# A change to a kernel

A Trainium2 kernel in raw Bass. Each change is traced through the code before it is run; then its result is given, and at the end why.

## The inputs

From the reference program:

~~~python
kernel_name = 'mk_flamingo_gated_d1_seqx_r4_f62d6f'
~~~

The reference program's inputs, by name, type and shape:

~~~text
x: float32 [16, 100, 512]
ctx_2048: float32 [16, 361, 512]
mask_BxS2_bf1: bool [16, 361]
g_xattn: float32 [1]
g_ffn: float32 [1]
L0_xattn_Wq: float32 [512, 512]
L0_xattn_Wk: float32 [512, 128]
L0_xattn_Wv: float32 [512, 128]
L0_xattn_Wo: float32 [512, 512]
L0_ffn_w_gate: float32 [2048, 512]
L0_ffn_w_up: float32 [2048, 512]
L0_ffn_w_down: float32 [512, 2048]
L0_ffn_ln_weight: float32 [2048]
~~~

## The kernel

This version passes the check below. Parts that the changes do not touch are left out, as marked.

~~~python
from contextlib import ExitStack
import concourse.bass as bass
from concourse import mybir
F32 = mybir.dt.float32
F32R = mybir.dt.float32r
BF16 = mybir.dt.bfloat16
U8 = mybir.dt.uint8
U16 = mybir.dt.uint16
ALU = mybir.AluOpType
ACT = mybir.ActivationFunctionType
AX_X = mybir.AxisListType.X
P = 128
B, SQ, D = 16, 100, 512
# ... lines 14 to 16 left out
G, HPG, DH = 4, 4, 32
H = G * HPG
HQ = HPG * SQ
# ... lines 20 to 24 left out
T = B * SQ
NT, TAIL = T // P, T % P
KT = 121
KT_AT = [0, 120, 240]
KT_USED = [120, 120, 121]
UNITS = len(KT_AT) * G
PAIRS = H // 2
ROWS_S = 3 * DH + 5
ROWS = ROWS_S + 2
XG = 4
WCH = 3 * C
QCH = 1024
QN = WCH * F // QCH
MASKED = float(2 ** 100)
ROUND = float(1.5 * 2 ** 23)
MIDDLE = 2 ** 14
LN_EPS, Q_EPS, RMS_EPS = 1e-5, 1e-5, 1e-6
ABS_EARLY = 5
ABS_AT = {2: 5, 4: 6, 6: 7, 8: 8, 10: 9, 12: 10, 14: 11}
SCORES_AT = {8 + i: (i // 4, 2 * (i % 4)) for i in range(8)}
# ... lines 45 to 63 stand in the diff
    def at(offset, name, shape, dt):
        return nc.alloc_sbuf_tensor_at(name, shape, dt, offset=offset)
    def size(shape, dt):
        n = 2 if dt == BF16 else 4
        for s in shape[1:]:
            n *= s
        return (n + 31) // 32 * 32
    def new(name, shape, dt):
        t = at(place[0], name, shape, dt)
        place[0] += size(shape, dt)
        return t
    def over(start, *specs):
        got = []
        for name, shape, dt in specs:
            got.append(at(start, name, shape, dt))
            start += size(shape, dt)
        return got, start
    ident = new("ident", [P, P], F32)
    small = new("small", [P, 224], F32)
# ... lines 83 to 87 left out
    o_t = new("o_t", [P, HPG, T], F32)
# ... lines 89 to 101 left out
    (qs_late, ks_late), r_wo = over(r_c, ("qs_late", [ROWS, G, HQ], F32R), ("ks_late", [ROWS, G, SKP], F32R))
    qs = [qs_late if i == LATE_SLOT else new(f"qs{i}", [ROWS, G, HQ], F32R) for i in range(SLOTS)]
    ks = [ks_late if i == LATE_SLOT else new(f"ks{i}", [ROWS, G, SKP], F32R) for i in range(SLOTS)]
    r_p = place[0]
    p_t = new("p_t", [KT, UNITS, HQ], F32)
# ... lines 107 to 109 left out
    (wq_f, wq_h, wq_l, xh1, abs_a0, abs_a1), e = over(
        r_w, ("wq_f", [P, C, D], F32), ("wq_h", [P, C, D], F32R), ("wq_l", [P, C, D], F32R),
        ("xh1", [P, C, HQ], F32R), ("abs_a0", [P, F], F32), ("abs_a1", [P, F], F32))
# ... lines 113 to 115 left out
    qhl, e = over(r_o, *((f"qhl{i}", [P, XG, 2, HQ], F32R) for i in range(2)))
    assert e <= r_v
    abs_b = [over(r_o + i * size([P, XG, 2, HQ], F32R), (f"abs_b{i}", [P, F], F32))[0][0] for i in range(2)]
    abs_bufs = [abs_a0, abs_a1, *abs_b]
    (xl0, xl1, xt0), e = over(r_v, ("xl0", [P, C, HQ], F32R), ("xl1", [P, C, HQ], F32R), ("xt0", [SQ, XG, D], F32))
    assert e <= r_c
    (xh0, xt1), r_x = over(r_p, ("xh0", [P, C, HQ], F32R), ("xt1", [SQ, XG, D], F32))
# ... lines 123 to 125 left out
    nm_q = new("nm_q", [SQ, 2 * H], F32R)
    nm_t = new("nm_t", [2 * H, SQ], F32R)
    row_max = [new(f"row_max{i}", [SQ, H], F32) for i in range(2)]
    inv_sum = new("inv_sum", [P, HQ], F32)
    sum_kept = new("sum_kept", [P, HQ], F32)
    log_sum = new("log_sum", [P, HQ], F32)
    assert place[0] <= nc.sbuf_usable_end
    end_all = place[0]
    (aq_f,), e = over(r_x, ("aq_f", [ROWS, G, HQ], F32))
# ... lines 135 to 138 left out
    (wo_f, wo_h, wo_l), e = over(
        r_wo, ("wo_f", [P, HPG, D], F32), ("wo_h", [P, HPG, D], F32R), ("wo_l", [P, HPG, D], F32R))
    assert e <= r_i
    (oh, ol), e = over(r_wo, ("oh", [P, HPG, P], F32R), ("ol", [P, HPG, P], F32R))
# ... lines 143 to 179 left out
    q_scratch = nc.dram_tensor("q_scratch", [B, 2, P, HQ], F32, kind="Internal").ap()
# ... lines 181 to 184 left out
    with ctx:
# ... lines 186 to 189 left out
        bank = [psum(f"bank{i}", [P, 512]) for i in range(4)]
        wide = [psum(f"wide{i}", [P, 2, 512]) for i in range(2)]
        bank4 = [wide[0][:, 0, :], wide[0][:, 1, :], wide[1][:, 0, :], wide[1][:, 1, :]]
# ... lines 193 to 195 left out
        wo_in = sem("wo_in")
# ... lines 197 to 225 left out
        s_done, s_maxed = sem("s_done"), sem("s_maxed")
        nm_split, nm_turned, nm_ready, nm_in = sem("nm_split"), sem("nm_turned"), sem("nm_ready"), sem("nm_in")
# ... lines 228 to 230 left out
        o_copied = sem("o_copied")
# ... lines 232 to 239 left out
        xd_ready, scale_step, scales_ready, c_ready = sem("xd_ready"), sem("scale_step"), sem("scales_ready"), sem("c_ready")
        ident_set = sem("ident_set")
        xq_rounded, first_turned, first_ready = sem("xq_rounded"), sem("first_turned"), sem("first_ready")
        x_whole, xq_turned = sem("x_whole"), sem("xq_turned")
        gu_done, silu_done, h_done = sem("gu_done"), sem("silu_done"), sem("h_done")
        sq_done, z_done, zmax_done = sem("sq_done"), sem("z_done"), sem("zmax_done")
        rms_step, rms_sum_set, rms_var_set, rms_set = sem("rms_step"), sem("rms_sum_set"), sem("rms_var_set"), sem("rms_set")
        qs_ready, dq_ready = sem("qs_ready"), sem("dq_ready")
        x1_kept = sem("x1_kept")
        y_rounded = sem("y_rounded")
        y_whole = [sem(f"y_whole{n}") for n in range(2)]
        y_turned = [sem(f"y_turned{n}") for n in range(2)]
        down_done, out_ready = sem("down_done"), sem("out_ready")
        out_stored = [sem(f"out_stored{i}") for i in range(2)]
        def pairs_loop(eng, first, count, step):
            with eng.Fori(0, count // 2) as i:
                for j in range(2):
                    step(i * 2 + (first + j), (first + j) % 2, i + (first + j) // 2)
        def abs_buffer(n):
            return n % 2 if n < ABS_EARLY else 2 + (n - ABS_EARLY) % 2
        def abs_count(n):
            return (n if n < ABS_EARLY else n - ABS_EARLY) // 2 + 1
        def qk_count(b):
            return 96 * (b // SLOTS + 1)
        def ffn_steps(eng, step):
            for t in range(3):
                step(t, t % 2, t // 2)
            pairs_loop(eng, 3, 6, step)
            for t, rows in ((9, (P, P, P)), (10, (P, P, TAIL)), (11, (P, P, 0))):
                step(t, t % 2, t // 2, *rows)
        block = ctx.enter_context(nc.Block())
        @block.sync
        def _(sp):
            def load_x(s):
                if s >= 2:
                    sp.wait_ge(xt_done, (s - 1) * C)
                sp.dma_start(xt[s % 2][:, :, :], x[s * XG:(s + 1) * XG].rearrange("b q d -> q b d")).then_inc(x_in[s % 2], 16)
            for k in range(XG):
                sp.dma_start(xt[0][:, k, :], x[k]).then_inc(x_first[k], 16)
            for dst, src in ((ident[:, :], eye), (gate_in, gates.rearrange("(a n) -> a n", a=1).broadcast_to([P, 2])),
                             (aq_f[96:101, :, :], alibi_q), (ak_f[96:103, :, :], alibi_k), (mask_u[:, :], mask)):
                sp.dma_start(dst, src).then_inc(const_in, 16)
            sp.dma_start(wq_f[:, :, :], wq).then_inc(wq_in, 16)
            load_x(1)
# ... lines 284 to 290 left out
            def store_q(s):
                sp.wait_ge(qh_ready, (s + 1) * HPG)
                sp.wait_ge(ql_ready, (s + 1) * HPG)
# ... lines 294 to 307 left out
            def store_max(b):
                sp.wait_ge(nm_ready, b + 1)
                for part in range(2):
                    sp.dma_start(qs[b % SLOTS][ROWS_S + part:ROWS_S + part + 1, :, :].bitcast(F32).rearrange("p g (h q) -> p (g h) q", h=HPG),
                                 nm_t[H * part:H * part + H, :].bitcast(F32)).then_inc(nm_in, 16)
# ... lines 313 to 325 left out
            for b in range(B):
                if b + CT_BUFS < B:
                    load_ct(b + CT_BUFS)
                if b in QK_STEPS:
                    i = QK_STEPS[b]
                    if i == 0:
                        sp.wait_ge(mask_stored, 16)
                        sp.wait_ge(alibi_set, 6)
                        for k in range(2):
                            sp.wait_ge(q_stored[k], 16 * (B // 2))
                    sp.wait_ge(kl_ready, i + 1)
                    load_qk(i)
            def attention_step(b):
                if b == 1:
                    store_max(0)
                    sp.wait_ge(kl_ready, B)
                    load_qk(LATE_SLOT)
                elif b > 2:
                    store_max(b - 1)
# ... lines 345 to 352 stand in the diff
                for r in range(0, P, rows):
                    sp.dma_start(xb[par][r:r + rows, :], x_rows[bass.ds(t * P, rows)]).then_inc(xb_in[par], 16)
            for b in range(1, B + 1):
                attention_step(b)
                if b == 14:
                    sp.wait_ge(pv_done, 36)
                    load_xb(0, 0)
                    load_xb(1, 1)
            sp.wait_ge(quant_done, QN)
            sp.dma_start(lnw[:, :], ln_w.rearrange("(a n) -> a n", a=1).broadcast_to([P, F])).then_inc(lnw_in, 16)
            def store_out(t, par, rows=P):
                sp.wait_ge(out_ready, t + 1)
                sp.dma_start(out_rows[bass.ds(t * P, rows)], ob[par][0:rows, :]).then_inc(out_stored[par], 16)
            def turn_y(t, rows=P):
                if not (isinstance(t, int) and t == 0):
                    sp.wait_ge(down_done, t)
                for n in range(2):
                    sp.wait_ge(y_whole[n], t + 1)
                    sp.dma_start_transpose(yq[:, 8 * n:8 * n + 8, 0:rows],
# ... lines 372 to 401 left out
        def _(pool):
            def passed():
                pool.sem_inc(pool_passed, 1)
            def x_rstd(s, par, turn):
                pool.wait_ge(mv_done, (s + 1) * XG)
                passed()
                nc.gpsimd.tensor_scalar(var_eps[par][0:SQ, :], mv[par][0:SQ, 1:2 * XG:2], LN_EPS, None, ALU.add).then_inc(var_set, 1)
                pool.wait_ge(var_set, s + 1)
                nc.gpsimd.tensor_tensor(rstd[par][0:SQ, :], var_eps[par][0:SQ, :],
                                        minus_half[0:SQ, :].broadcast_to([SQ, XG]), ALU.pow).then_inc(rstd_set, 1)
# ... lines 412 to 449 left out
            def o_low(t, rows=P):
                pool.wait_ge(oh_ready, t + 1)
                for r in range(0, P, rows):
                    op = nc.gpsimd.tensor_tensor(ol[:, :, r:r + rows], o_t[:, :, bass.ds(t * P, rows)], oh[:, :, r:r + rows].bitcast(F32),
# ... lines 454 to 475 left out
            def keep_x1(t, par, turn, rows=P):
                pool.wait_ge(x1_ready, t + 1)
                if not (isinstance(t, int) and t < 2):
                    pool.wait_ge(out_stored[par], turn * 16)
                passed()
                nc.gpsimd.tensor_copy(ob[par][0:rows, :], x1[par][0:rows, :]).then_inc(x1_kept, 1)
            def ffn_step(t, par, turn, rows=P, ahead=P, ahead2=P):
# ... lines 483 to 494 left out
                keep_x1(t, par, turn, rows)
# ... lines 496 to 509 left out
        def _(act):
            def copy_high(dst, src, scale=1.0):
                return nc.scalar.activation(dst, src, ACT.Identity, scale=scale)
            def x_high(s):
                for c in range(C):
                    act.wait_ge(xt_done, s * C + (c + 1))
                    if c == 0 and s > 1:
                        act.wait_ge(q_done, (s - 1) * HPG)
                    copy_high(xh[s % 2][:, c, :], bank[c][:, 0:HQ]).then_inc(xh_ready, 1)
# ... lines 519 to 530 left out
            def q_high(s, heads):
                for h in heads:
                    act.wait_ge(q_done, s * HPG + (h + 1))
                    if h == 0 and s > 1:
                        act.wait_ge(q_stored[s % 2], 16 * XG * (s // 2))
                    copy_high(qhl[s % 2][:, :, 0, h * SQ:(h + 1) * SQ], bank4[h][:, 0:HQ].rearrange("p (b q) -> p b q", b=XG),
                              scale=float(DH) ** -0.5).then_inc(qh_ready, 1)
            def split_ctx(b):
# ... lines 539 to 541 left out
                copy_high(cth[b % 2][:, :], ct[b % CT_BUFS][:, :]).then_inc(cth_ready, 1)
            act.wait_ge(wq_in, 16)
            copy_high(wq_h[:, :, :], wq_f[:, :, :]).then_inc(wq_high, 1)
            x_high(0)
            act.wait_ge(wkv_in, 32 * C)
            copy_high(wk_h[:, :, :], wk_f[:, :, :]).then_inc(wk_high, 1)
# ... lines 548 to 566 left out
            def ctx_step(b):
                if b in ABS_AT and ABS_AT[b] + 1 < WCH:
                    load_abs(ABS_AT[b] + 1)
                if b + 1 < B:
                    split_ctx(b + 1)
                act.wait_ge(v_done, b + 1)
                copy_high(v_all[:, b, :], bank[2 + b % 2][0:KT, 0:3 * P]).then_inc(v_ready, 1)
                act.wait_ge(k_done, b + 1)
                copy_high(k_all[:, b, 0, :], bank[b % 2][:, 0:SKP]).then_inc(kh_ready, 1)
                if b == 12:
                    turned_max(0)
                if b in ABS_AT:
                    sum_abs(ABS_AT[b])
                if b == 0:
                    load_abs(ABS_EARLY)
            def exps(b, *units):
                for j in units:
                    act.wait_ge(st_done, b * UNITS + (j + 1))
                    if j % G == 0 and b > 0:
                        act.wait_ge(pv_done, b * 3 - (2 - j // G))
                    nc.scalar.activation(p_t[:, j, :], bank[j % 2][0:KT, 0:HQ], ACT.Exp).then_inc(exp_done, 1)
            def turned_max(b):
                act.wait_ge(nm_turned, b + 1)
                if b > 0:
                    act.wait_ge(nm_in, b * 32)
                copy_high(nm_t[:, :], wide[1][0:2 * H, 0, 400:400 + SQ]).then_inc(nm_ready, 1)
            def keep_pv(b):
                act.wait_ge(pv_done, b * 3 + 3)
                if b > 0:
                    act.wait_ge(newton_step, b * 2 - 1)
                nc.scalar.activation(sum_kept[:, :], bank[3][:, 0:HQ], ACT.Identity).then_inc(o_copied, 1)
                nc.scalar.activation(o_t[:, :, b * SQ:(b + 1) * SQ], bank[2][:, 0:HQ].rearrange("p (h q) -> p h q", h=HPG),
                                     ACT.Identity).then_inc(o_copied, 1)
            def log_sums(b):
                act.wait_ge(o_copied, b * 2 + 1)
                if not (isinstance(b, int) and b == 0):
                    act.wait_ge(o_ready, b)
                nc.scalar.activation(log_sum[:, :], sum_kept[:, :], ACT.Ln).then_inc(log_ready, 1)
            def inverse_sums(b):
                act.wait_ge(log_ready, b + 1)
                nc.scalar.activation(inv_sum[:, :], log_sum[:, :], ACT.Exp, scale=-1.0).then_inc(inv_ready, 1)
            def o_high(t, rows=P):
                if isinstance(t, int) and t < 4:
                    act.wait_ge(o_ready, O_TILES[t])
                if not (isinstance(t, int) and t == 0):
                    act.wait_ge(wo_done, t)
                for r in range(0, P, rows):
                    op = copy_high(oh[:, :, r:r + rows], o_t[:, :, bass.ds(t * P, rows)])
                op.then_inc(oh_ready, 1)
            def xq_round(t, rows=P):
                act.wait_ge(scales_ready, t + 1)
                if isinstance(t, int) and t == 1:
                    act.wait_ge(first_turned, 1)
                elif not (isinstance(t, int) and t == 0):
                    act.wait_ge(x_whole, t - 1)
                nc.scalar.activation(xq_f[0:rows, :], xd[0:rows, :], ACT.Identity,
                                     bias=(round_mid if isinstance(t, int) and t == 0 else round_up)[0:rows],
                                     scale=f_s[0:rows]).then_inc(xq_rounded, 1)
            def xq_whole(t, rows=P):
                act.wait_ge(xq_rounded, t + 1)
                if not (isinstance(t, int) and t == 1):
                    act.wait_ge(xq_turned, (t - 1) * 16)
                nc.scalar.activation(x_int[0:rows, :], xq_f[0:rows, :], ACT.Identity, bias=minus_round[0:rows]).then_inc(x_whole, 1)
            def first_out():
                act.wait_ge(first_turned, 1)
# ... lines 632 to 670 stand in the diff
                act.wait_ge(gu_done, t * NJ + (j + 1))
                if not (isinstance(t, int) and t == 0 and j < 2):
                    act.wait_ge(h_done, t * NJ + (j - 1))
                nc.scalar.activation(silu_g[j % 2][0:rows, :], wide[j % 2][0:rows, 0, :], ACT.Silu,
                                     scale=f_cg[par][0:rows]).then_inc(silu_done, 1)
            def square(t, n, rows):
                act.wait_ge(h_done, t * NJ + 2 * (n + 1))
                if not (isinstance(t, int) and t == 0 and n == 0):
                    act.wait_ge(sq_done, t * 2 + n)
                if n == 0 and not (isinstance(t, int) and t == 0):
                    act.wait_ge(rms_sum_set, t)
                nc.scalar.activation(sq_junk[0:rows, :], h[0:rows, F // 2 * n:F // 2 * (n + 1)], ACT.Square,
                                     accum_out=f_ssq[0:rows, n:n + 1]).then_inc(sq_done, 1)
            def y_round(t, par, n, rows=P):
                if n == 0:
                    act.wait_ge(qs_ready, t + 1)
                half = z[par][0:rows, F // 2 * n:F // 2 * (n + 1)]
                nc.scalar.activation(half, half, ACT.Identity, bias=round_up[0:rows],
                                     scale=f_qs[par][0:rows]).then_inc(y_rounded, 1)
            def y_second(t, par, rows=P):
                act.wait_ge(y_rounded, t * 2 + 2)
                if not (isinstance(t, int) and t == 0):
                    act.wait_ge(y_turned[1], t * 16)
                nc.scalar.activation(y_int[0:rows, F // 2:F], z[par][0:rows, F // 2:F], ACT.Identity,
                                     bias=minus_round[0:rows]).then_inc(y_whole[1], 1)
            nc.scalar.preload_act_table_set("silu_and_others")
            def ffn_step(t, par, turn, rows=P, ahead=P, ahead2=P):
                behind = not (isinstance(t, int) and t == 0)
                second = isinstance(t, int) and t == 1
                if behind and not second:
                    y_round(t - 1, 1 - par, 0)
                silu(t, par, 0, rows)
                if behind:
                    y_round(t - 1, 1 - par, 0 if second else 1)
                silu(t, par, 1, rows)
                if second:
                    y_round(t - 1, 1 - par, 1)
                if behind:
                    y_second(t - 1, 1 - par)
                else:
                    keep_pv(B - 1)
                    xq_round(1)
                    xq_whole(1)
                if ahead2:
                    o_high(t + 2, ahead2)
                silu(t, par, 2, rows)
                if ahead and behind:
                    xq_round(t + 1, ahead)
                    xq_whole(t + 1, ahead)
                silu(t, par, 3, rows)
                square(t, 0, rows)
                square(t, 1, rows)
            def square_halves(j):
                act.wait_ge(h_done, NT * NJ + (j + 1))
                if j == 0:
                    act.wait_ge(sq_done, NT * 2)
                    act.wait_ge(rms_sum_set, NT)
                c = slice(512 * j, 512 * j + 512)
                nc.scalar.activation(sq_junk[:, c], h[:, c], ACT.Square, accum_out=f_ssq[:, j:j + 1]).then_inc(half_sums, 1)
            ffn_steps(act, ffn_step)
            y_round(NT - 1, 1, 0)
            silu(NT, 0, 0)
            silu(NT, 0, 1)
# ... lines 734 to 738 left out
            nc.scalar.activation(z[0][:, 0:512], z[0][:, 0:512], ACT.Identity, bias=round_up, scale=f_qs[0]).then_inc(first_rounded, 1)
        @block.vector
        def _(dve):
# ... lines 742 to 751 left out
            def stats_x(s, par):
                if s > 0:
                    dve.wait_ge(x_in[par], 16 * ((s + 1) // 2))
                for k in range(XG):
                    if s == 0:
                        dve.wait_ge(x_first[k], 16)
                    nc.vector.bn_stats(bn6[par][0:SQ, 6 * k:6 * k + 6], xt[par][:, k, :]).then_inc(bn_done, 1)
                for k in range(XG):
                    dve.wait_ge(bn_done, XG * s + k + 1)
                    nc.vector.bn_aggr(mv[par][0:SQ, 2 * k:2 * k + 2], bn6[par][0:SQ, 6 * k:6 * k + 6]).then_inc(mv_done, 1)
            def norm_x(s, par):
                dve.wait_ge(rstd_set, s + 1)
                for k in range(XG):
                    nc.vector.tensor_scalar(xt[par][:, k, :], xt[par][:, k, :], mv[par][0:SQ, 2 * k:2 * k + 1],
                                            rstd[par][0:SQ, k:k + 1], ALU.subtract, ALU.mult).then_inc(xn_ready, 1)
            def x_low(s):
                for c in range(C):
                    dve.wait_ge(xh_ready, s * C + c + 1)
                    nc.vector.tensor_tensor(xl[s % 2][:, c, :], bank[c][:, 0:HQ], xh[s % 2][:, c, :].bitcast(F32), ALU.subtract).then_inc(xl_ready, 1)
            def q_low(s, heads):
                for h in heads:
                    dve.wait_ge(qh_ready, s * HPG + h + 1)
                    nc.vector.scalar_tensor_tensor(
                        out=qhl[s % 2][:, :, 1, h * SQ:(h + 1) * SQ], in0=bank4[h][:, 0:HQ].rearrange("p (b q) -> p b q", b=XG),
                        scalar=float(DH) ** -0.5, in1=qhl[s % 2][:, :, 0, h * SQ:(h + 1) * SQ].bitcast(F32),
# ... lines 777 to 808 left out
            def ctx_step(b):
# ... lines 810 to 812 left out
                nc.vector.tensor_tensor(k_all[:, b, 1, :], bank[b % 2][:, 0:SKP], k_all[:, b, 0, :].bitcast(F32), ALU.subtract).then_inc(kl_ready, 1)
# ... lines 814 to 816 left out
            def weight_scales():
                dve.wait_ge(w_total, 1)
                nc.vector.tensor_scalar(w_mean, wide[1][:, 1, 400:403], 1.0 / (D * F), Q_EPS, ALU.mult, ALU.max).then_inc(wstat, 1)
# ... lines 820 to 825 left out
            def largest_scores(b, u):
                dve.wait_ge(s_done, b * PAIRS + (u + 1))
                nc.vector.tensor_reduce(row_max[b % 2][:, 2 * u:2 * u + 2], wide[u % 2][0:SQ, :, 0:SK], AX_X, ALU.max).then_inc(s_maxed, 1)
            def split_max(b):
                dve.wait_ge(s_maxed, b * PAIRS + PAIRS)
                if b > 0:
                    dve.wait_ge(nm_turned, b)
                nc.vector.tensor_scalar(nm_q[:, 0:H], row_max[b % 2][:, :], -1.0, None, ALU.mult).then_inc(nm_split, 1)
                dve.wait_ge(nm_split, b * 2 + 1)
                nc.vector.scalar_tensor_tensor(out=nm_q[:, H:2 * H], in0=row_max[b % 2][:, :], scalar=-1.0,
                                               in1=nm_q[:, 0:H].bitcast(F32), op0=ALU.mult, op1=ALU.subtract).then_inc(nm_split, 1)
            def normalise(b, step):
                if step == 0:
                    dve.wait_ge(inv_ready, b + 1)
                    nc.vector.tensor_tensor(log_sum[:, :], sum_kept[:, :], inv_sum[:, :], ALU.mult).then_inc(newton_step, 1)
                elif step == 1:
                    dve.wait_ge(newton_step, b * 2 + 1)
                    nc.vector.scalar_tensor_tensor(out=log_sum[:, :], in0=log_sum[:, :], scalar=2.0, in1=inv_sum[:, :],
                                                   op0=ALU.subtract, op1=ALU.mult).then_inc(newton_step, 1)
                else:
                    dve.wait_ge(newton_step, b * 2 + 2)
                    o = o_t[:, :, bass.ds(b * SQ, SQ)]
                    nc.vector.scalar_tensor_tensor(out=o, in0=o, scalar=-1.0, in1=log_sum[:, :].rearrange("p (h q) -> p h q", h=HPG),
                                                   op0=ALU.mult, op1=ALU.mult).then_inc(o_ready, 1)
            for b in range(B):
# ... lines 851 to 853 left out
                if b in SCORES_AT:
                    old, first = SCORES_AT[b]
                    for u in range(first, first + 2):
                        largest_scores(old, u)
                if b == 11:
                    split_max(0)
            def normalise_last():
                dve.wait_ge(o_copied, B * 2)
                nc.vector.reciprocal(inv_sum[:, :], sum_kept[:, :]).then_inc(newton_step, 1)
                dve.wait_ge(newton_step, B * 2 - 1)
                o = o_t[:, :, (B - 1) * SQ:B * SQ]
                nc.vector.tensor_tensor(o, o, inv_sum[:, :].rearrange("p (h q) -> p h q", h=HPG), ALU.mult).then_inc(o_ready, 1)
            split_max(1)
            weight_sums()
            weight_scales()
            for b in range(2, B):
                for u in range(PAIRS):
                    largest_scores(b, u)
                    if b >= 3:
# ... lines 873 to 878 stand in the diff
            def residual(t, par, turn, rows=P):
                r = slice(0, rows)
                dve.wait_ge(wo_done, t + 1)
                dve.wait_ge(xb_in[par], turn * 16 + (32 if isinstance(t, int) and t == NT else 16))
                if not (isinstance(t, int) and t < 2):
                    dve.wait_ge(x1_kept, t - 1)
                product = wide[t][:, t, :] if isinstance(t, int) and t < 2 else bank[0][:, :]
                nc.vector.scalar_tensor_tensor(out=x1[par][r, :], in0=product[r, :], scalar=gate_t[r, 0:1], in1=xb[par][r, :],
                                               op0=ALU.mult, op1=ALU.add).then_inc(x1_ready, 1)
            def x1_stats(t, par, rows=P):
                dve.wait_ge(x1_ready, t + 1)
                nc.vector.bn_stats(f_bn[0:rows], x1[par][0:rows, :]).then_inc(ln_step, 1)
            def x1_mean_var(t, rows=P):
                dve.wait_ge(ln_step, t * 2 + 1)
                dve.sem_inc(dve_passed, 1)
                nc.vector.bn_aggr(f_mv[0:rows], f_bn[0:rows]).then_inc(ln_step, 1)
            def center(t, par, rows=P):
                r = slice(0, rows)
# ... lines 897 to 919 left out
            def by_up(t, j, rows=P):
# ... lines 921 to 925 left out
                nc.vector.tensor_tensor(h[r, 512 * j:512 * j + 512], silu_g[j % 2][r, :], wide[j % 2][r, 1, :], ALU.mult).then_inc(h_done, 1)
# ... lines 927 to 952 left out
            def second_sublayer(t, par, rows=P):
# ... lines 954 to 956 left out
                nc.vector.scalar_tensor_tensor(out=ob[par][r, :], in0=bank[1][r, :], scalar=f_dq[par][r], in1=ob[par][r, :],
                                               op0=ALU.mult, op1=ALU.add).then_inc(out_ready, 1)
            def ffn_step(t, par, turn, rows=P, ahead=P, ahead2=P):
# ... lines 960 to 964 left out
                if ahead and not first:
                    residual(t + 1, 1 - par, (t + 1) // 2 if isinstance(t, int) else turn + par, ahead)
# ... lines 967 to 991 left out
            nc.vector.tensor_copy(ident_b[:, :], ident[:, :]).then_inc(ident_set, 1)
# ... lines 993 to 997 left out
            for step in range(3):
                normalise(B - 3, step)
# ... lines 1000 to 1002 left out
            for step in range(3):
                normalise(B - 2, step)
# ... lines 1005 to 1016 left out
            def halves_joined():
# ... lines 1018 to 1022 left out
                nc.vector.tensor_tensor(f_ssq[:, 0:1], f_half[:, 0:1], bank[3][:, 0:1], ALU.add).then_inc(half_sums, 1)
                nc.vector.tensor_tensor(f_zm, f_half[:, 1:2], bank[3][:, 1:2], ALU.max).then_inc(rms_step, 1)
# ... lines 1025 to 1044 left out
        def _(pe):
# ... lines 1046 to 1053 left out
            def turn_x(s):
                for c in range(C):
                    for k in range(XG):
# ... lines 1057 to 1060 left out
                        mm = nc.tensor.transpose(bank[c][:, k * SQ:(k + 1) * SQ], xt[s % 2][:, k, c * P:(c + 1) * P], ident[0:SQ, 0:SQ])
                    mm.then_inc(xt_done, 1)
            def project_q(s, heads):
# ... lines 1064 to 1066 left out
                for h in heads:
                    if s > 0:
                        pe.wait_ge(ql_ready, HPG * (s - 1) + h + 1)
                    cs = slice(h * P, (h + 1) * P)
                    three_pass(bank4[h][:, 0:HQ], [((wq_h[:, c, cs], wq_l[:, c, cs]), (xh[s % 2][:, c, :], xl[s % 2][:, c, :]))
# ... lines 1072 to 1079 left out
            def ctx_step(b):
# ... lines 1081 to 1084 left out
                for kt, k0 in enumerate(KT_AT):
                    for c in range(C):
                        mm = nc.tensor.matmul(bank[2 + b % 2][0:KT, kt * P:(kt + 1) * P], tile[:, c * SK + k0:c * SK + k0 + KT],
                                              wv_f[:, c, :], start=(c == 0), stop=(c == C - 1))
                mm.then_inc(v_done, 1)
                pe.wait_ge(ctl_ready, b + 1)
                if b >= 2:
                    pe.wait_ge(kl_ready, b - 1)
                three_pass(bank[b % 2][:, 0:SKP], [((wk_h[:, c, :], wk_l[:, c, :]),
                                                    (cth[b % 2][:, c * SK:c * SK + SKP], ctl[b % 2][:, c * SK:c * SK + SKP]))
                                                   for c in range(C)]).then_inc(k_done, 1)
            def weight_totals():
                pe.wait_ge(wstat, 1)
                pe.wait_ge(s_maxed, 2 * PAIRS)
                nc.tensor.matmul(wide[1][:, 1, 400:403], ones_all[:, :], w_sum, start=True, stop=True).then_inc(w_total, 1)
            def scores(b, u):
                if u == 0:
                    pe.wait_ge(qk_in[b % SLOTS], qk_count(b))
                if b == 2 and u == 1:
# ... lines 1104 to 1110 stand in the diff
                    mm = nc.tensor.matmul(wide[u % 2][0:SQ, k, 0:SKP], qs[b % SLOTS][0:ROWS_S, g, h * SQ:(h + 1) * SQ],
                                          ks[b % SLOTS][0:ROWS_S, g, :], start=True, stop=True)
                mm.then_inc(s_done, 1)
            def scores_t(b, j):
                kt, g = divmod(j, G)
                if j == 0:
                    pe.wait_ge(nm_in, b * 32 + 32)
                    if b == 0:
                        pe.wait_ge(v_ready, B)
                        pe.wait_ge(kl_ready, B)
                if b > 0 or j > 1:
                    pe.wait_ge(exp_done, b * UNITS + (j - 1))
                nc.tensor.matmul(bank[j % 2][0:KT, 0:HQ], ks[b % SLOTS][:, g, KT_AT[kt]:KT_AT[kt] + KT], qs[b % SLOTS][:, g, :],
                                 start=True, stop=True).then_inc(st_done, 1)
            def values_and_sums(b, kt):
                n = KT_USED[kt]
                pe.wait_ge(exp_done, b * UNITS + G * (kt + 1))
                if kt == 0 and b > 0:
                    pe.wait_ge(o_copied, b * 2)
                for g in range(G):
                    nc.tensor.matmul(bank[2][32 * g:32 * g + 32, 0:HQ], v_all[0:n, b, kt * P + DH * g:kt * P + DH * (g + 1)],
                                     p_t[0:n, kt * G + g, :], start=(kt == 0), stop=(kt == 2), tile_position=(0, 32 * g))
                for g in range(G):
                    mm = nc.tensor.matmul(bank[3][32 * g:32 * g + 32, 0:HQ], ones_keys[0:n, :], p_t[0:n, kt * G + g, :],
                                          start=(kt == 0), stop=(kt == 2), tile_position=(0, 32 * g))
                mm.then_inc(pv_done, 1)
            def turn_maxima(b):
                pe.wait_ge(nm_split, b * 2 + 2)
                nc.tensor.transpose(wide[1][0:2 * H, 0, 400:400 + SQ], nm_q[:, :].bitcast(F32), ident[0:SQ, 0:SQ]).then_inc(nm_turned, 1)
            def behind(b, u):
                for kind, old, n in BEHIND[u]:
                    if not 0 <= b - old < B:
                        continue
                    if kind == "t":
# ... lines 1145 to 1151 stand in the diff
            for b in range(B):
                ctx_step(b)
                if b == 12:
                    turn_maxima(0)
                if b in SCORES_AT:
                    new, first = SCORES_AT[b]
                    for u in range(first, first + 2):
                        scores(new, u)
            for u in range(PAIRS):
                if u > 0:
                    behind(1, u)
            weight_totals()
            for b in range(2, B):
                for u in range(PAIRS):
                    scores(b, u)
                    behind(b, u)
            def attention_out(t, rows=P):
                pe.wait_ge(ol_ready, t + 1)
                if isinstance(t, int) and t == 0:
                    pe.wait_ge(wo_low, 1)
                    pe.wait_ge(s_maxed, B * PAIRS)
                elif isinstance(t, int) and t == 1:
                    pe.wait_ge(s_maxed, B * PAIRS)
                else:
                    pe.wait_ge(x1_ready, t)
                dst = wide[t][:, t, :] if isinstance(t, int) and t < 2 else bank[0][:, :]
                three_pass(dst[0:rows, :], [((oh[:, h, 0:rows], ol[:, h, 0:rows]), (wo_h[:, h, :], wo_l[:, h, :]))
                                                for h in range(HPG)]).then_inc(wo_done, 1)
            def first_turn_xq():
                pe.wait_ge(xq_rounded, 1)
                pe.wait_ge(nm_ready, B)
                pe.wait_ge(ident_set, 1)
                dst = wide[1][:, 0, :].bitcast(BF16)
# ... lines 1185 to 1188 left out
            def gate_up(t, par, blocks, rows=P):
                for j in blocks:
                    if j == 0 and isinstance(t, int) and t == 0:
                        pe.wait_ge(first_ready, 1)
                    elif j == 0:
# ... lines 1194 to 1196 left out
                    for m in range(2):
                        for c in range(C):
                            mm = nc.tensor.matmul(wide[j % 2][0:rows, m, :], xq[par][:, c, 0:rows],
                                                  w_q[:, m * C + c, 512 * j:512 * j + 512], start=(c == 0), stop=(c == C - 1))
                    mm.then_inc(gu_done, 1)
            def down(t, n, rows=P):
                if n == 0 and not (isinstance(t, int) and t == 0):
                    pe.wait_ge(out_ready, t)
                pe.wait_ge(y_turned[n], t * 16 + 16)
                for k in range(8 * n, 8 * n + 8):
                    mm = nc.tensor.matmul(bank[1][0:rows, :], yq[:, k, 0:rows], w_q[:, 2 * C + k // 4, (k % 4) * D:(k % 4 + 1) * D],
                                          start=(k == 0), stop=(k == FC - 1))
                if n == 1:
                    mm.then_inc(down_done, 1)
            def ffn_step(t, par, turn, rows=P, ahead=P, ahead2=P):
                behind = not (isinstance(t, int) and t == 0)
                second = isinstance(t, int) and t == 1
                if second:
                    gate_up(t, par, (0, 1), rows)
                if ahead and behind:
                    attention_out(t + 1, ahead)
                if behind and not second:
                    gate_up(t, par, (0, 1), rows)
                gate_up(t, par, (2, 3), rows)
# ... lines 1221 to 1229 stand in the diff
            scores_t(B - 1, 5)
            values_and_sums(B - 1, 0)
            scores_t(B - 1, 6)
            scores_t(B - 1, 7)
            first_turn_xq()
            attention_out(1)
            scores_t(B - 1, 8)
            scores_t(B - 1, 9)
            values_and_sums(B - 1, 1)
            gate_up(0, 0, (0,))
            scores_t(B - 1, 10)
            scores_t(B - 1, 11)
            pe.wait_ge(x1_ready, 2)
            gate_up(0, 0, (1,))
            values_and_sums(B - 1, 2)
            def gate_up_halves(j):
                if j == 0:
                    pe.wait_ge(xq_turned, NT * 16)
                pe.wait_ge(h_done, NT * NJ + (j - 1))
                for m in range(2):
                    for c in range(C):
                        for i in range(2):
                            f0 = 512 * (j + 2 * i)
                            mm = nc.tensor.matmul(wide[j][64 * i:64 * i + 64, m, :], xq[0][:, c, 64 * i:64 * i + 64],
# ... lines 1254 to 1256 left out
            def swap_halves():
                pe.wait_ge(half_sums, 4)
                for i in range(2):
                    mm = nc.tensor.matmul(bank[3][64 * i:64 * i + 64, 0:2], ident[:, 64 - 64 * i:128 - 64 * i], f_half[:, 0:2],
                                          start=True, stop=True, tile_position=(0, 64 * i))
                mm.then_inc(halves_swapped, 1)
            def down_halves():
                pe.wait_ge(out_ready, NT)
                pe.wait_ge(halves_turned, 16)
                for k in range(8):
                    for i in range(2):
                        f = 8 * i + k
                        mm = nc.tensor.matmul(bank[1][0:TAIL, :], yq_halves[:, k, 64 * i:64 * i + 64],
# ... lines 1270 to 1279 left out
def _constants():
# ... lines 1281 to 1283 left out
    slopes = (np.float32(2.0 ** -0.5) ** np.arange(1, H + 1, dtype=np.float32)).astype(np.float32)
    m = np.repeat(slopes[:, None], SQ, 1)
    mq = (m * np.arange(SQ, dtype=np.float32)[None, :]).astype(np.float32)
# ... lines 1287 to 1291 left out
    return rows_q.reshape(5, G, HQ), rows_k.reshape(7, G, SKP), np.eye(P, dtype=np.float32)
def kernel(x, ctx_2048, mask_BxS2_bf1, g_xattn, g_ffn, L0_xattn_Wq, L0_xattn_Wk, L0_xattn_Wv, L0_xattn_Wo,
# ... lines 1294 to 1300 left out
    wq = by_chunk(L0_xattn_Wq).reshape(P, C, G, HPG, DH).transpose(0, 1, 3, 4, 2).reshape(P, C, D)
    wo = np.asarray(L0_xattn_Wo).reshape(G, HPG, DH, D).transpose(0, 2, 1, 3).reshape(P, HPG, D)
# ... lines 1303 to 1305 left out
    given = {
# ... lines 1307 to 1310 left out
        "wq": wq, "wk": by_chunk(L0_xattn_Wk).reshape(P, C, G, DH).transpose(0, 1, 3, 2).reshape(P, C, P), "wv": by_chunk(L0_xattn_Wv), "wo": wo,
# ... lines 1312 to 1318 left out
    out = nc.dram_tensor("out", (B, SQ, D), F32, kind="ExternalOutput").ap()
# ... lines 1320 to 1322 left out
~~~

## The check

Each version is built for the chip and then run in the instruction-level simulator with its race detector on. The run must end, and the outputs must be finite and agree with the reference within bounds. A version can fail by a data race, a semaphore race, a deadlock, NaN or inf, wrong values, a read of memory that it has not written, or a refusal by the build. The simulator fills memory that was never written with NaN and refuses most reads of bytes that still belong to an earlier tile.

## Change 1, to the kernel above

~~~diff
--- before.py
+++ after.py
@@ -45,19 +45,18 @@
 QK_STEPS = {5: 0, 9: 1, 13: 2}
 SLOTS = 4
 LATE_SLOT = 3
-STEPS = B + 2
 STORED_K = 2 * SKP * 4
 QUANT_BYTES = QCH * 2
-NORMALISE_BEHIND = {3: (0, 1), 5: (2,)}
+NORMALISE_BEHIND = {5: (0, 1)}
 O_TILES = (2, 3, 4, B)
-BEHIND = {0: [("t", 2, 4), ("t", 2, 5), ("pv", 2, 0), ("turn", 1, 0), ("t", 2, 6), ("t", 2, 7)],
-          1: [("t", 2, 8)],
-          2: [("t", 2, 9), ("t", 2, 10)],
-          3: [("t", 2, 11), ("pv", 2, 1)],
-          4: [("t", 1, 0)],
-          5: [("t", 1, 1), ("t", 1, 2), ("pv", 2, 2)],
-          6: [("t", 1, 3)],
-          7: []}
+BEHIND = {0: [],
+          1: [("turn", 1, 0), ("t", 2, 4), ("t", 2, 5), ("pv", 2, 0)],
+          2: [("t", 2, 6), ("t", 2, 7)],
+          3: [("t", 2, 8), ("t", 2, 9)],
+          4: [],
+          5: [("t", 2, 10), ("t", 2, 11), ("pv", 2, 1), ("t", 1, 0)],
+          6: [],
+          7: [("t", 1, 1), ("t", 1, 2), ("pv", 2, 2), ("t", 1, 3)]}
 def flamingo_block(nc, x, ctx_t, mask, gates, wq, wk, wv, wo, w_ffn, ln_w, alibi_q, alibi_k, eye, out):
     base = (nc.sbuf_base + 31) // 32 * 32
     place = [base]
@@ -345,8 +344,8 @@
                 if 2 <= b < B - 2:
                     sp.wait_ge(st_done, (b - 1) * UNITS)
                     load_qk(b + 2)
-                if b == 8:
-                    sp.dma_start(wo_f[:, :, :], wo).then_inc(wo_in, 16)
+                if 5 <= b <= 8:
+                    sp.dma_start(wo_f[:, b - 5, :], wo[:, b - 5, :]).then_inc(wo_in, 16)
             def load_xb(t, par, rows=P):
                 if not (isinstance(t, int) and t < 2):
                     sp.wait_ge(x1_ready, t - 1)
@@ -632,39 +631,44 @@
                 nc.scalar.activation(xq[0][:, :, :], wide[1][:, 0, :].bitcast(U16)[:, 0:C * P].rearrange("p (c n) -> p c n", c=C),
                                      ACT.Identity, bias=minus_mid).then_inc(first_ready, 1)
             def attention_step(b):
+                if 2 <= b <= B:
+                    turned_max(b - 1)
                 if b >= 2:
-                    exps(b - 2, 4, 5)
+                    exps(b - 2, 4)
                 if b >= 3:
                     log_sums(b - 3)
-                    inverse_sums(b - 3)
-                if 2 <= b <= B:
-                    turned_max(b - 1)
-                if b == B + 1:
-                    xq_round(0)
                 if b >= 2:
-                    exps(b - 2, 6, 7)
+                    exps(b - 2, 5, 6, 7)
                 if b == B:
                     o_high(1)
-                if b == B + 1:
-                    first_out()
                 if b >= 2:
-                    exps(b - 2, 8, 9, 10, 11)
-                if b <= B:
-                    exps(b - 1, 0, 1, 2)
-                if 2 <= b <= B:
+                    exps(b - 2, 8, 9)
+                if b >= 3:
+                    inverse_sums(b - 3)
+                if b >= 2:
+                    exps(b - 2, 10, 11)
+                exps(b - 1, 0, 1, 2, 3)
+                if b >= 2:
                     keep_pv(b - 2)
-                if b <= B:
-                    exps(b - 1, 3)
+            def last_attention_step():
+                exps(B - 1, 4, 5)
+                log_sums(B - 2)
+                inverse_sums(B - 2)
+                xq_round(0)
+                exps(B - 1, 6, 7)
+                first_out()
+                exps(B - 1, 8, 9, 10, 11)
             for b in range(B):
                 ctx_step(b)
-            for b in range(1, STEPS):
+            for b in range(1, B + 1):
                 attention_step(b)
                 if b == 9:
-                    act.wait_ge(wo_in, 16)
+                    act.wait_ge(wo_in, 64)
                     copy_high(wo_h[:, :, :], wo_f[:, :, :]).then_inc(wo_high, 1)
                 if b == B - 2:
                     act.wait_ge(wo_low, 1)
                     o_high(0)
+            last_attention_step()
             def silu(t, par, j, rows=P):
                 if j == 0:
                     act.wait_ge(c_ready, t * 3 + 1)
@@ -873,6 +877,8 @@
                         for step in NORMALISE_BEHIND.get(u, ()):
                             normalise(b - 3, step)
                 split_max(b)
+                if b >= 3:
+                    normalise(b - 3, 2)
                 if b == 10:
                     dve.wait_ge(wo_high, 1)
                     nc.vector.tensor_tensor(wo_l[:, :, :], wo_f[:, :, :], wo_h[:, :, :].bitcast(F32), ALU.subtract).then_inc(wo_low, 1)
@@ -1104,7 +1110,7 @@
                     pe.wait_ge(w_scale_set, 1)
                 if b > 0 or u > 1:
                     pe.wait_ge(s_maxed, b * PAIRS + (u - 1))
-                if b > 0 and u == 1:
+                if b > 0 and u == 3:
                     pe.wait_ge(nm_ready, b)
                 for k in range(2):
                     g, h = divmod(2 * u + k, HPG)
@@ -1145,7 +1151,7 @@
                         scores_t(b - old, n)
                     elif kind == "pv":
                         values_and_sums(b - old, n)
-                    else:
+                    elif b > old:
                         turn_maxima(b - old)
             pe.wait_ge(wk_low, 1)
             pe.wait_ge(pads_set, 1)
@@ -1221,9 +1227,9 @@
                 if behind:
                     down(t - 1, 0)
                     down(t - 1, 1)
-            behind(B, 0)
+            behind(B, 1)
             attention_out(0)
-            for u in range(1, PAIRS):
+            for u in range(2, PAIRS):
                 behind(B, u)
             pe.wait_ge(quant_done, QN)
             scores_t(B - 1, 4)
~~~

### Trace

1. The diff, hunk by hunk.
- Constants: `STEPS` goes; `NORMALISE_BEHIND` keeps steps 0 and 1, at u=5; `BEHIND` moves "turn" from u=0 to u=1 and regroups `scores_t` (banks 0, 1) and `values_and_sums` (banks 2, 3).
- SP: the `wo_f` load becomes four DMAs at b=5..8, each +16 on `wo_in`.
- ACT: `turned_max(b-1)` comes first in a step; `log_sums` and `inverse_sums` are separated; `keep_pv` follows exp 3; step B+1 becomes `last_attention_step`; the `wo_in` wait is 64.
- DVE: `normalise(b-3, 2)` follows `split_max(b)` (`newton_step`, `o_ready`).
- PE `scores`: the `nm_ready` wait moves from u=1 to u=3 (`wide[1]`).
- PE `behind`: the turn is issued only for `b > old`.
- PE tail: `behind(B, 1)` precedes `attention_out(0)`; the loop starts at u=2.

2. Users of the bank `wide[1][:, 0, :]` for the scores and their maxima, 512 fp32 columns, one 2 KiB bank.
- `scores(b, u)` with odd u writes `wide[u % 2][0:SQ, k, 0:SKP]`, partitions 0..99.
- `largest_scores(b, u)` on DVE reads `wide[u % 2][0:SQ, :, 0:SK]`.
- `turn_maxima` writes `wide[1][0:2 * H, 0, 400:400 + SQ]`, partitions 0..31.
- `turned_max` on ACT reads those same columns and then increments `nm_ready`.
All four touch quadrant 0 of this bank. The Trainium skill, "PSUM — Partial Sum Buffer", states that two different engines on one bank and quadrant at once collide, even at disjoint columns and even read against read, and that the guard must go by bank and quadrant.

3. Is `scores(1, 1)` still ordered behind `turned_max(0)`? `SCORES_AT[12]` is i=4, so `(1, 0)`. At b=12 PE issues `ctx_step(12)`, `turn_maxima(0)`, `scores(1, 0)`, `scores(1, 1)`. ACT at b=12 waits `k_done` 13, copies k, then `turned_max(0)` waits `nm_turned` 1 and reads the bank. The old line `if b > 0 and u == 1: pe.wait_ge(nm_ready, b)` held `scores(1, 1)` until that read was complete. The new waits of the two calls are `qk_in` (u=0), `s_maxed >= 7` and `s_maxed >= 8`; the `w_scale_set` wait applies only to b=2. `s_maxed` 8 comes from `largest_scores(0, 7)` at DVE b=11, before the transpose, and says nothing of ACT's read. The first `nm_ready` wait is now in `scores(1, 3)` at b=13. The PE write of `scores(1, 1)`, and DVE's `largest_scores(1, 1)` after `s_done` 10, are therefore unordered with ACT's read on the same bank and quadrant. This is a bank conflict.

4. Does the moved turn clear DVE's read in the main loop? At b=2 PE issues `scores(2, 1)`, which raises `s_done` to 18, then `turn_maxima(1)`, whose only wait is `nm_split >= 4`. `split_max(1)` stands on DVE before the loop over b, so it precedes `largest_scores(2, 1)`. That reduce waits only `s_done >= 18`. The transpose and the reduce are both released at the end of `scores(2, 1)`, and ACT's `turned_max(1)` follows on the same bank with no `s_maxed` wait. In the old order the turn stood at u=0, when the last `wide[1]` read was covered by `nm_split`. The same pattern holds at b=9 (`nm_split >= 18`, `s_done >= 74`) and b=15 (`nm_split >= 30`, `s_done >= 122`). At b=16 no scores run, and `nm_split >= 32` covers every reduce. Fourteen trips carry this second conflict.

5. Turn counts. `behind(1, 1)` has `b - old = 0`, and `b > old` is false, so batch 0 is turned once, at b=12. Turns 1..15 come at b=2..16; `nm_turned` reaches 16, matching `turned_max(15)`. `split_max(b)` waits `nm_turned >= b` before rewriting `nm_q`, which closes that overwrite.

6. Does `turned_max(b-1)` at the head of an ACT step form a cycle? It needs `scores(b, 0)` and `scores(b, 1)`, which wait `qk_in` and `s_maxed`. `load_qk(b)` is issued in SP step b-2 behind `st_done >= (b-3)*12`, met at PE (b-2, u=5). `nm_in >= (b-1)*32` comes from the previous `store_max`. The call `store_max(1)` is not among the printed lines. On the printed waits no cycle forms.

7. PE against ACT at b=5 (batch 3 late, batch 4 early). `scores_t(3, 4)` waits `exp_done >= 39`, `scores_t(3, 5)` and `values_and_sums(3, 0)` wait 40; exp (3, 3) ran in ACT step 4. `o_copied >= 6` comes from `keep_pv(2)`, the last item of step 4, whose `pv_done >= 9` was issued at (4, u=7). exp (3, 4) waits `pv_done >= 8`, issued at (4, u=5); exp (3, 8) waits 9. exp (4, 0) waits `pv_done >= 10`, issued at (5, u=1). `scores_t(4, 0)` at u=5 waits `exp_done >= 47` and `nm_in >= 160`, from `store_max(4)` after `turned_max(4)`. Every producer is earlier in its own stream. All 12 units and 3 pv calls per batch remain in `BEHIND`.

8. Normalise chain at b=5. `log_sums(2)` waits `o_ready >= 2`, from `normalise(1, 2)` after `split_max(4)`, so `log_sum` is free. `inverse_sums(2)` waits `log_ready >= 3`, so the write of `inv_sum` follows the same guard. DVE at u=5 waits `inv_ready >= 3`, which needs exps 8 and 9, fed at PE u=3. `keep_pv(3)` waits `newton_step >= 5`, set by `normalise(2, 0)`, which protects `sum_kept`. At b=15 `normalise(12, 2)` gives `o_ready` 13, the value `log_sums(13)` waits for.

9. `wo_f`. Slices 0..3 cover HPG=4; four DMAs give 64, and ACT waits for the full 64 after its step 9. The first write now comes in SP step 5, behind `st_done >= 48`. The earlier owner of the bytes at `r_wo` is in lines that are left out, so the safety of the earlier start cannot be decided.

10. Tail. `behind(16, 0)` is empty. `o_high(1)` waits `wo_done >= 1` from `attention_out(0)`, issued before `scores_t(14, 6)`, and `o_ready >= 3`. `first_turn_xq` keeps `nm_ready >= B` before writing `wide[1][:, 0, :]`. `last_attention_step` repeats the old step 17 in the old order. DVE lines 993 to 997, ahead of `normalise(13, ...)`, are left out; `inverse_sums(13)` now comes after exps 8 and 9, which PE feeds with no printed DVE wait beyond those of `turn_maxima(15)` and `attention_out(0)`.

11. Weighing. No count mismatch or wait cycle shows in the printed lines. Steps 3 and 4 each leave accesses from different engines unordered on quadrant 0 of `wide[1][:, 0, :]`, on every schedule. The first met is `scores(1, 1)` against `turned_max(0)` at b=12; the transpose against `largest_scores(b, 1)` follows from b=2 of the main loop. The bytes are disjoint, so a pass remains possible if only bytes are compared. The forecast is a data race by PSUM bank conflict.

Verdict before the run: it fails with a data race (chance of passing: 10 in 100).

### Result

The version failed with a data race.

~~~text
PsumBankConflict: PSUM bank conflict (core 0): Activation READ(wide1) and the earlier PE WRITE(wide1) both use PSUM bank 6, partitions 0-31, and nothing orders them: the earlier instruction is PE instruction #588 and engine Activation is only synchronized with PE instructions through #585.
Prior Instruction I-4319 :  PE Matmult wait:S[s_maxed]>=8 out=[dt.float32@wide1_set:[[1024, 100], [1, 362]]] in=[dt.float32r@ks1_73_set:[[1448, 101], [1, 362]], dt.float32r@qs1_70_set+200:[[1600, 101], [1, 100]]] start_tensor_calc=True stop_tensor_calc=True tile_size=(128, 128) tile_position=(0, 0) 
Current Instruction I-1350 : ACT Activation wait:S[nm_turned]>=1 out=[dt.float32r@nm_t_95_set:[[100, 32], [1, 100]]] in=[dt.float32@wide1_set+400:[[1024, 32], [1, 100]], 0, 1, 0] func=ActivationFunctionType.Identity  update:S[nm_ready]++1
~~~

## Trying a fix

Step 3 found this: PE #588 is `scores(1, 1)`, whose `s_maxed` wait is 8, against `turned_max(0)` waiting `nm_turned` 1. Batch 1 needs `nm_ready` at u=1 again. Step 4's sibling needs the transpose to wait for `largest_scores(b, 1)`.

~~~diff
--- before.py
+++ after.py
@@ -1111,5 +1111,5 @@
                 if b > 0 or u > 1:
                     pe.wait_ge(s_maxed, b * PAIRS + (u - 1))
-                if b > 0 and u == 3:
+                if b > 0 and u == (1 if b == 1 else 3):
                     pe.wait_ge(nm_ready, b)
                 for k in range(2):
@@ -1143,4 +1143,6 @@
             def turn_maxima(b):
                 pe.wait_ge(nm_split, b * 2 + 2)
+                if 0 < b < B - 1:
+                    pe.wait_ge(s_maxed, (b + 1) * PAIRS + 2)
                 nc.tensor.transpose(wide[1][0:2 * H, 0, 400:400 + SQ], nm_q[:, :].bitcast(F32), ident[0:SQ, 0:SQ]).then_inc(nm_turned, 1)
             def behind(b, u):
~~~

`scores(1, 1)` again waits for `nm_ready` 1. Turns 1 to 14 wait for `s_maxed` 18 up to 122, reached by reduces whose scores PE has already issued, so no cycle appears; turn 15 is exempt, since 130 would exceed 128. `scores(b, 3)` still waits for ACT's read. The early `wo_f` load and the left-out DVE tail could still hide a second fault, but a pass is likelier. Chance of passing: 77 in 100.

The patched version passed the check.

The pass confirms that both waits together build, end and leave no reported conflict. It does not prove the `s_maxed` wait alone, and the patched version was not run on a chip. The patch cures the fault with true ordering. It gives up the overlap of turns 1 to 14, and of the `scores_t` queued behind them on PE, with the reduce of the same trip (turn n with `largest_scores(n + 1, 1)`). Turning before `scores(b, 1)`, with the `nm_ready` wait back at u=1, would also order these accesses; that was not run, and the tail, which now starts at `behind(B, 1)`, would still have to issue turn 15.

## Why change 1 failed

Two engines on one PSUM bank and quadrant collide even at disjoint columns, by the Trainium skill, "PSUM — Partial Sum Buffer". Before the change `if b > 0 and u == 1: pe.wait_ge(nm_ready, b)` held the first scores write to this bank of every batch after batch 0 behind ACT's read, and the turn (at b=12 for batch 0, at u=0 for the later ones) preceded that write. With the wait at u=3, nothing holds `scores(1, 1)` behind `turned_max(0)`. On a chip an overlap raises `PSUM_COLLISION` and the reader can get wrong maxima (not run).

The trace in hindsight. Step 3 decided it, resting on the bank and quadrant rule of step 2. The result settles the doubt in step 11: for two different engines in PSUM the check compares bank and quadrant, not bytes. Step 4's conflict was never reported, since the first run stopped earlier; the patched version orders that pair as well, so no run tested it alone. Steps 6, 9 and 10 rested in part on left-out lines and said so. The patched version keeps the four `wo_f` DMAs, the early turns and the new tail, and it passed, so the check found no fault in them.

To carry over. When a wait that guards a shared PSUM bank, or an access to it, moves, list every access to that bank and quadrant between the old and new position, prologue trips included, and find a wait or a chain of waits that orders each cross-engine pair; disjoint columns give no protection.
